# Whole four-layer hybrid block (gated delta rule, expert mixture, causal attention, expert mixture) with hand-placed semaphores and instruction lists recorded per engine

A Trainium2 kernel in raw Bass, reviewed for correctness before it was run.

## The reference

~~~python
import numpy as np
import jax
import jax.numpy as jnp
def _softmax(x, axis=-1):
    return jax.nn.softmax(x, axis=axis)
def _gelu(x):
    return jax.nn.gelu(x, approximate=True)
def _silu(x):
    return jax.nn.silu(x)
def _sigmoid(x):
    return jax.nn.sigmoid(x)
def _layernorm(x, axis=-1, eps=1e-05):
    m = jnp.mean(x, axis=axis, keepdims=True)
    v = jnp.var(x, axis=axis, keepdims=True)
    return (x - m) / jnp.sqrt(v + eps)
def _scatter_add(tgt, idx, src, axis=0):
    return tgt.at[idx].add(src)
def _segment_sum(src, seg, n):
    return jax.ops.segment_sum(src, seg, n)
kernel_name = 'mk_hybrid_d1_jaxref_r4_43a52b'
def setup_inputs(seed: int=0):
    np.random.seed(seed)
    _w = jnp.asarray
    def _L0_attn_a_setup():
        import jax, jax.numpy as jnp
        import numpy as np
        B, S, H_HID, H = (4, 1024, 256, 16)
        D = H_HID // H
        def _gated_deltanet(x, Wq, bq, Wk, bk, Wv, bv, Wbeta, bbeta, Wo, bo):
            batch, seq, _ = x.shape
            q = (x @ Wq + bq).reshape(batch, seq, H, D)
            k = (x @ Wk + bk).reshape(batch, seq, H, D)
            v = (x @ Wv + bv).reshape(batch, seq, H, D)
            k = k / (jnp.linalg.norm(k, axis=-1, keepdims=True) + 1e-06)
            beta = jax.nn.sigmoid(x @ Wbeta + bbeta)[..., None]
            q = jnp.transpose(q, (1, 0, 2, 3))
            k = jnp.transpose(k, (1, 0, 2, 3))
            v = jnp.transpose(v, (1, 0, 2, 3))
            beta = jnp.transpose(beta, (1, 0, 2, 3))
            def _step(Sm, inputs):
                q_t, k_t, v_t, beta_t = inputs
                Sk = jnp.einsum('bhde,bhe->bhd', Sm, k_t)
                delta = v_t - Sk
                Sm = Sm + beta_t[..., None] * jnp.einsum('bhd,bhe->bhde', delta, k_t)
                o_t = jnp.einsum('bhde,bhe->bhd', Sm, q_t)
                return (Sm, o_t)
            S0 = jnp.zeros((batch, H, D, D), dtype=x.dtype)
            _, outputs = jax.lax.scan(_step, S0, (q, k, v, beta))
            outputs = jnp.transpose(outputs, (1, 0, 2, 3)).reshape(batch, seq, H_HID)
            return outputs @ Wo + bo
        key = jax.random.key(seed)
        ks = jax.random.split(key, 12)
        sc = 1.0 / np.sqrt(H_HID)
        return {'x': jax.random.normal(ks[0], (B, S, H_HID), jnp.float32), 'Wq': jax.random.normal(ks[1], (H_HID, H_HID), jnp.float32) * sc, 'bq': jnp.zeros((H_HID,), jnp.float32), 'Wk': jax.random.normal(ks[2], (H_HID, H_HID), jnp.float32) * sc, 'bk': jnp.zeros((H_HID,), jnp.float32), 'Wv': jax.random.normal(ks[3], (H_HID, H_HID), jnp.float32) * sc, 'bv': jnp.zeros((H_HID,), jnp.float32), 'Wbeta': jax.random.normal(ks[4], (H_HID, H), jnp.float32) * sc, 'bbeta': jnp.zeros((H,), jnp.float32), 'Wo': jax.random.normal(ks[5], (H_HID, H_HID), jnp.float32) * sc, 'bo': jnp.zeros((H_HID,), jnp.float32)}
    _L0_attn_a_in = _L0_attn_a_setup()
    def _L0_attn_b_setup():
        import math
        import jax, jax.numpy as jnp
        import numpy as np
        D_MODEL = 256
        N_HEADS = 16
        HEAD_DIM = D_MODEL // N_HEADS
        ROPE_BASE = 10000.0
        EPS = 1e-06
        def rmsnorm(x, w, eps=EPS):
            xf = x.astype(jnp.float32)
            rms = jax.lax.rsqrt(jnp.mean(xf * xf, axis=-1, keepdims=True) + eps)
            return (xf * rms).astype(x.dtype) * w
        def apply_rope(x, cos, sin):
            d2 = x.shape[-1] // 2
            x1, x2 = (x[..., :d2], x[..., d2:])
            c = cos[None, None, :, :]
            s = sin[None, None, :, :]
            return jnp.concatenate([x1 * c - x2 * s, x2 * c + x1 * s], axis=-1)
        key = jax.random.key(seed)
        ks = jax.random.split(key, 7)
        B, T = (2, 512)
        x = jax.random.normal(ks[0], (B, T, D_MODEL), dtype=jnp.float32)
        scale = 1.0 / math.sqrt(D_MODEL)
        Wq = jax.random.normal(ks[1], (D_MODEL, D_MODEL), dtype=jnp.float32) * scale
        Wk = jax.random.normal(ks[2], (D_MODEL, D_MODEL), dtype=jnp.float32) * scale
        Wv = jax.random.normal(ks[3], (D_MODEL, D_MODEL), dtype=jnp.float32) * scale
        Wo = jax.random.normal(ks[4], (D_MODEL, D_MODEL), dtype=jnp.float32) * scale
        q_norm_w = jnp.ones((HEAD_DIM,), dtype=jnp.float32)
        k_norm_w = jnp.ones((HEAD_DIM,), dtype=jnp.float32)
        return {'x': x, 'Wq': Wq, 'Wk': Wk, 'Wv': Wv, 'Wo': Wo, 'q_norm_w': q_norm_w, 'k_norm_w': k_norm_w}
    _L0_attn_b_in = _L0_attn_b_setup()
    def _L0_ffn_setup():
        import jax, jax.numpy as jnp
        import numpy as np
        from jax import lax
        DIM = 256
        INTER = 128
        N_EXPERTS = 16
        TOPK = 4
        ROUTE_SCALE = 2.5
        VOCAB = 8000
        def _silu_and_mul(gu):
            gate, up = jnp.split(gu, 2, axis=-1)
            return jax.nn.silu(gate) * up
        key = jax.random.key(seed)
        ks = jax.random.split(key, 8)
        x = jax.random.normal(ks[0], (2, 128, DIM), dtype=jnp.float32)
        input_ids = jax.random.randint(ks[1], (2, 128), 0, VOCAB)
        s = 0.02
        gate_w = jax.random.normal(ks[2], (N_EXPERTS, DIM), dtype=jnp.float32) * s
        gate_b = jax.random.normal(ks[3], (N_EXPERTS,), dtype=jnp.float32) * s
        w13 = jax.random.normal(ks[4], (N_EXPERTS, 2 * INTER, DIM), dtype=jnp.float32) * s
        w2 = jax.random.normal(ks[5], (N_EXPERTS, DIM, INTER), dtype=jnp.float32) * s
        w13_s = jax.random.normal(ks[6], (2 * INTER, DIM), dtype=jnp.float32) * s
        w2_s = jax.random.normal(ks[7], (DIM, INTER), dtype=jnp.float32) * s
        return {'x': x, 'input_ids': input_ids, 'gate_w': gate_w, 'gate_b': gate_b, 'w13': w13, 'w2': w2, 'w13_s': w13_s, 'w2_s': w2_s}
    _L0_ffn_in = _L0_ffn_setup()
    _d = {'L0_attn_a_x': _L0_attn_a_in['x'], 'L0_attn_a_Wq': _L0_attn_a_in['Wq'], 'L0_attn_a_bq': _L0_attn_a_in['bq'], 'L0_attn_a_Wk': _L0_attn_a_in['Wk'], 'L0_attn_a_bk': _L0_attn_a_in['bk'], 'L0_attn_a_Wv': _L0_attn_a_in['Wv'], 'L0_attn_a_bv': _L0_attn_a_in['bv'], 'L0_attn_a_Wbeta': _L0_attn_a_in['Wbeta'], 'L0_attn_a_bbeta': _L0_attn_a_in['bbeta'], 'L0_attn_a_Wo': _L0_attn_a_in['Wo'], 'L0_attn_a_bo': _L0_attn_a_in['bo'], 'L0_attn_b_Wq': _L0_attn_b_in['Wq'], 'L0_attn_b_Wk': _L0_attn_b_in['Wk'], 'L0_attn_b_Wv': _L0_attn_b_in['Wv'], 'L0_attn_b_Wo': _L0_attn_b_in['Wo'], 'L0_attn_b_q_norm_w': _L0_attn_b_in['q_norm_w'], 'L0_attn_b_k_norm_w': _L0_attn_b_in['k_norm_w'], 'L0_ffn_input_ids': _L0_ffn_in['input_ids'], 'L0_ffn_gate_w': _L0_ffn_in['gate_w'], 'L0_ffn_gate_b': _L0_ffn_in['gate_b'], 'L0_ffn_w13': _L0_ffn_in['w13'], 'L0_ffn_w2': _L0_ffn_in['w2'], 'L0_ffn_w13_s': _L0_ffn_in['w13_s'], 'L0_ffn_w2_s': _L0_ffn_in['w2_s']}
    _x0 = _d['L0_attn_a_x']
    _d['L0_attn_a_x'] = jax.random.normal(jax.random.fold_in(jax.random.key(seed), 1), (16, 512, 256), dtype=_x0.dtype)
    del _x0
    return _d
def reference(L0_attn_a_x, L0_attn_a_Wq, L0_attn_a_bq, L0_attn_a_Wk, L0_attn_a_bk, L0_attn_a_Wv, L0_attn_a_bv, L0_attn_a_Wbeta, L0_attn_a_bbeta, L0_attn_a_Wo, L0_attn_a_bo, L0_attn_b_Wq, L0_attn_b_Wk, L0_attn_b_Wv, L0_attn_b_Wo, L0_attn_b_q_norm_w, L0_attn_b_k_norm_w, L0_ffn_input_ids, L0_ffn_gate_w, L0_ffn_gate_b, L0_ffn_w13, L0_ffn_w2, L0_ffn_w13_s, L0_ffn_w2_s):
    def _L0_attn_a_ref(x, Wq, bq, Wk, bk, Wv, bv, Wbeta, bbeta, Wo, bo):
        import jax, jax.numpy as jnp
        import numpy as np
        B, S, H_HID, H = (4, 1024, 256, 16)
        D = H_HID // H
        def _gated_deltanet(x, Wq, bq, Wk, bk, Wv, bv, Wbeta, bbeta, Wo, bo):
            batch, seq, _ = x.shape
            q = (x @ Wq + bq).reshape(batch, seq, H, D)
            k = (x @ Wk + bk).reshape(batch, seq, H, D)
            v = (x @ Wv + bv).reshape(batch, seq, H, D)
            k = k / (jnp.linalg.norm(k, axis=-1, keepdims=True) + 1e-06)
            beta = jax.nn.sigmoid(x @ Wbeta + bbeta)[..., None]
            q = jnp.transpose(q, (1, 0, 2, 3))
            k = jnp.transpose(k, (1, 0, 2, 3))
            v = jnp.transpose(v, (1, 0, 2, 3))
            beta = jnp.transpose(beta, (1, 0, 2, 3))
            def _step(Sm, inputs):
                q_t, k_t, v_t, beta_t = inputs
                Sk = jnp.einsum('bhde,bhe->bhd', Sm, k_t)
                delta = v_t - Sk
                Sm = Sm + beta_t[..., None] * jnp.einsum('bhd,bhe->bhde', delta, k_t)
                o_t = jnp.einsum('bhde,bhe->bhd', Sm, q_t)
                return (Sm, o_t)
            S0 = jnp.zeros((batch, H, D, D), dtype=x.dtype)
            _, outputs = jax.lax.scan(_step, S0, (q, k, v, beta))
            outputs = jnp.transpose(outputs, (1, 0, 2, 3)).reshape(batch, seq, H_HID)
            return outputs @ Wo + bo
        return _gated_deltanet(x, Wq, bq, Wk, bk, Wv, bv, Wbeta, bbeta, Wo, bo)
    def _L0_attn_b_ref(x, Wq, Wk, Wv, Wo, q_norm_w, k_norm_w):
        import math
        import jax, jax.numpy as jnp
        import numpy as np
        D_MODEL = 256
        N_HEADS = 16
        HEAD_DIM = D_MODEL // N_HEADS
        ROPE_BASE = 10000.0
        EPS = 1e-06
        def rmsnorm(x, w, eps=EPS):
            xf = x.astype(jnp.float32)
            rms = jax.lax.rsqrt(jnp.mean(xf * xf, axis=-1, keepdims=True) + eps)
            return (xf * rms).astype(x.dtype) * w
        def apply_rope(x, cos, sin):
            d2 = x.shape[-1] // 2
            x1, x2 = (x[..., :d2], x[..., d2:])
            c = cos[None, None, :, :]
            s = sin[None, None, :, :]
            return jnp.concatenate([x1 * c - x2 * s, x2 * c + x1 * s], axis=-1)
        B, T, d = x.shape
        H, hd = (N_HEADS, HEAD_DIM)
        q = (x @ Wq).reshape(B, T, H, hd).transpose(0, 2, 1, 3)
        k = (x @ Wk).reshape(B, T, H, hd).transpose(0, 2, 1, 3)
        v = (x @ Wv).reshape(B, T, H, hd).transpose(0, 2, 1, 3)
        q = rmsnorm(q, q_norm_w)
        k = rmsnorm(k, k_norm_w)
        inv_freq = 1.0 / ROPE_BASE ** (jnp.arange(0, hd, 2, dtype=jnp.float32) / hd)
        t = jnp.arange(T, dtype=jnp.float32)
        freqs = jnp.outer(t, inv_freq)
        cos, sin = (jnp.cos(freqs), jnp.sin(freqs))
        q = apply_rope(q, cos, sin)
        k = apply_rope(k, cos, sin)
        scale = 1.0 / math.sqrt(hd)
        attn = jnp.einsum('bhqd,bhkd->bhqk', q, k) * scale
        causal = jnp.triu(jnp.full((T, T), -jnp.inf, dtype=attn.dtype), k=1)
        attn = attn + causal[None, None, :, :]
        attn = jax.nn.softmax(attn, axis=-1)
        out = jnp.einsum('bhqk,bhkd->bhqd', attn, v)
        out = out.transpose(0, 2, 1, 3).reshape(B, T, d)
        return out @ Wo
    def _L0_ffn_ref(x, input_ids, gate_w, gate_b, w13, w2, w13_s, w2_s):
        import jax, jax.numpy as jnp
        import numpy as np
        from jax import lax
        DIM = 256
        INTER = 128
        N_EXPERTS = 16
        TOPK = 4
        ROUTE_SCALE = 2.5
        VOCAB = 8000
        def _silu_and_mul(gu):
            gate, up = jnp.split(gu, 2, axis=-1)
            return jax.nn.silu(gate) * up
        B, S, D = x.shape
        xt = x.reshape(-1, D)
        T = xt.shape[0]
        scores = jax.nn.sigmoid(xt.astype(jnp.float32) @ gate_w.T)
        biased = scores + gate_b
        _, idx = lax.top_k(biased, TOPK)
        w = jnp.take_along_axis(scores, idx, axis=-1)
        w = w / jnp.sum(w, axis=-1, keepdims=True)
        w = w * ROUTE_SCALE
        comb = jnp.zeros((T, N_EXPERTS), jnp.float32)
        comb = comb.at[jnp.arange(T)[:, None], idx].add(w)
        comb = comb.astype(x.dtype)
        def expert_body(y, args):
            w13_e, w2_e, c_e = args
            h = _silu_and_mul(xt @ w13_e.T)
            return (y + c_e[:, None] * (h @ w2_e.T), None)
        y, _ = lax.scan(expert_body, jnp.zeros_like(xt), (w13, w2, comb.T))
        y = y + _silu_and_mul(xt @ w13_s.T) @ w2_s.T
        return y.astype(x.dtype).reshape(B, S, D)
    x = L0_attn_a_x
    x = x + _L0_attn_a_ref(_layernorm(x, axis=-1), L0_attn_a_Wq, L0_attn_a_bq, L0_attn_a_Wk, L0_attn_a_bk, L0_attn_a_Wv, L0_attn_a_bv, L0_attn_a_Wbeta, L0_attn_a_bbeta, L0_attn_a_Wo, L0_attn_a_bo)
    x = x + _L0_ffn_ref(_layernorm(x, axis=-1), L0_ffn_input_ids, L0_ffn_gate_w, L0_ffn_gate_b, L0_ffn_w13, L0_ffn_w2, L0_ffn_w13_s, L0_ffn_w2_s)
    x = x + _L0_attn_b_ref(_layernorm(x, axis=-1), L0_attn_b_Wq, L0_attn_b_Wk, L0_attn_b_Wv, L0_attn_b_Wo, L0_attn_b_q_norm_w, L0_attn_b_k_norm_w)
    x = x + _L0_ffn_ref(_layernorm(x, axis=-1), L0_ffn_input_ids, L0_ffn_gate_w, L0_ffn_gate_b, L0_ffn_w13, L0_ffn_w2, L0_ffn_w13_s, L0_ffn_w2_s)
    return x
_drawn_inputs = setup_inputs
def setup_inputs(seed=0):
    import zlib
    import numpy as np
    out = dict(_drawn_inputs(seed))
    spreads = {'L0_attn_a_bq': (0.0, 0.1),
     'L0_attn_a_bk': (0.0, 0.1),
     'L0_attn_a_bv': (0.0, 0.1),
     'L0_attn_a_bbeta': (0.0, 0.1),
     'L0_attn_a_bo': (0.0, 0.1),
     'L0_attn_b_q_norm_w': (1.0, 0.6),
     'L0_attn_b_k_norm_w': (1.0, 0.6)}
    factors = {'L0_ffn_gate_w': 6.441,
     'L0_ffn_gate_b': 8.0,
     'L0_ffn_w13': 5.396,
     'L0_ffn_w2': 5.378,
     'L0_ffn_w13_s': 6.718,
     'L0_ffn_w2_s': 6.711}
    for name, (base, spread) in spreads.items():
        noise = np.random.default_rng([zlib.crc32(name.encode()), seed]).standard_normal(out[name].shape)
        drawn = base * np.exp(spread * noise) if base else spread * noise
        out[name] = jnp.asarray(drawn.astype(out[name].dtype))
    for name, factor in factors.items():
        out[name] = (out[name] * factor).astype(out[name].dtype)
    return out
~~~

## The kernel

A first version; none has passed the check yet.

The kernel runs the whole block on one core, with one recorded instruction list per engine and one counting semaphore per list. The delta-rule scan keeps all 256 batch-head states in SBUF, folds sqrt(beta) into k and v, and runs on VectorE. The next segment's projections and the previous segment's expert mixture are interleaved with the scan. The second phase runs RoPE attention and the mixture per batch from a DRAM scratch copy. Small rings of SBUF buffers and PSUM banks carry release tokens so that engines overlap.

~~~python
import numpy as np
import concourse.bass as bass
from concourse import mybir
from concourse.alu_op_type import AluOpType as ALU
FP = mybir.dt.float32
BF = mybir.dt.bfloat16
ACT = mybir.ActivationFunctionType
AX = mybir.AxisListType
NB, SEQ, D, H, HD = 16, 512, 256, 16, 16
NQ = SEQ // 128
NE, INTER = 16, 128
NX = NE + 1
BIG = 3.0e38
class Lane:
    def __init__(self, sem):
        self.sem, self.count, self.ops, self.seen = sem, 0, [], {}
    def wait(self, tokens):
        for sem, value in tokens:
            if self.seen.get(sem.name, 0) < value:
                self.seen[sem.name] = value
                self.ops.append(lambda eng, s=sem, v=value: eng.wait_ge(s, v))
    def __call__(self, fn, *tokens):
        self.wait(tokens)
        self.count += 1
        self.ops.append(lambda eng, f=fn, s=self.sem: f(eng).then_inc(s, 1))
        return (self.sem, self.count)
    def quiet(self, fn, *tokens):
        self.wait(tokens)
        self.ops.append(lambda eng, f=fn: f(eng))
    def play(self, eng):
        for op in self.ops:
            op(eng)
class Ring:
    def __init__(self, aps):
        self.aps, self.free, self.at = list(aps), [()] * len(aps), 0
    def get(self):
        n = self.at % len(self.aps)
        self.at += 1
        return n, self.aps[n], self.free[n]
    def put(self, n, *tokens):
        self.free[n] = tokens
def build(nc, T, out):
    def sb(name, shape, dt=FP):
        return nc.alloc_sbuf_tensor(name, shape, dt)
    psum = nc.alloc_psum_tensor("psum", [128, 8, 512], FP)
    x2_dram = nc.dram_tensor("x2_scratch", [NB * SEQ, D], FP, kind="Internal").ap()
    sems = {}
    def sem(name):
        sems[name] = nc.alloc_semaphore(name)
        return sems[name]
    PE, DV, AC, PO = (Lane(sem(n)) for n in ("s_pe", "s_dve", "s_act", "s_pool"))
    SP = Lane(sem("s_sp"))
    dma_sems = {}
    def dma(key, out_ap, in_ap, *tokens):
        if key not in dma_sems:
            dma_sems[key] = [sem("d_" + key), 0]
        s = dma_sems[key]
        s[1] += 16
        SP.quiet(lambda eng, s=s[0]: eng.dma_start(out_ap, in_ap).then_inc(s, 16), *tokens)
        return (s[0], s[1])
    def bc(ap, axis, n):
        u = ap.unsqueeze(axis)
        shape = list(u.shape)
        shape[axis] = n
        return u.broadcast_to(shape)
    def load(name, shape, dt=FP):
        t = sb("w_" + name, shape, dt)
        return t, dma(name, t[tuple(slice(None) for _ in shape)], T[name])
    ident, t_ident = load("ident", [128, 128])
    shared = sb("w_attn", [128, 3120])
    def load_shared(name, at, shape, *tokens):
        n = int(np.prod(shape))
        v = shared[:, at:at + n]
        if len(shape) == 2:
            v = v.rearrange("p (a b) -> p a b", a=shape[0])
        return v, dma(name, v, T[name], *tokens)
    wA, t_wA = load_shared("wA", 0, [2, 784])
    bA, t_bA = load_shared("bA", 1568, [784])
    rows = T["x"].rearrange("(b q p) d -> p b q d", q=NQ, p=128)
    out_rows = out.rearrange("(b q p) d -> p b q d", q=NQ, p=128)
    x2_rows = x2_dram.rearrange("(b q p) d -> p b q d", q=NQ, p=128)
    identb, t_identb = load("identb", [128, 128], BF)
    woA, t_woA = load_shared("woA", 2352, [2, D])
    boA, t_boA = load_shared("boA", 2864, [D])
    gw, t_gw = load("gw", [128, 2, NE])
    gb, t_gb = load("gb", [128, NE])
    sel, t_sel = load("sel", [48, NE], BF)
    w13T, t_w13 = load("w13T", [128, NX, 2, 2 * INTER])
    w2T, t_w2 = load("w2T", [128, NX, D])
    maskb, t_maskb = load("maskb", [128, 128], BF)
    hmask, t_hmask = load("hmask", [128, 8])
    cosT, t_cos = load("cosT", [128, NQ, HD])
    sinT, t_sin = load("sinT", [128, NQ, HD])
    region = sb("region", [128, 26624])
    def part(at, shape):
        n = int(np.prod(shape))
        v = region[:, at:at + n]
        names = " ".join(f"a{i}" for i in range(len(shape)))
        return v.rearrange(f"p ({names}) -> p {names}", **{f"a{i}": s for i, s in enumerate(shape)})
    xblk = Ring([sb(f"xblk{i}", [128, 4, D]) for i in range(1)])
    xnb = Ring([sb(f"xn{i}", [128, D]) for i in range(2)])
    xnT = Ring([sb(f"xnT{i}", [128, 2, 512]) for i in range(2)])
    small = Ring([sb(f"small{i}", [128, 4, 16]) for i in range(2)])
    rout = Ring([sb(f"rout{i}", [128, 4, 136]) for i in range(1)])
    cpart = Ring([sb(f"cpart{i}", [128, 4, 48], BF) for i in range(1)])
    combT = Ring([sb(f"combT{i}", [48, 512], BF) for i in range(2)])
    sil = Ring([sb(f"sil{i}", [128, 512]) for i in range(2)])
    hid = Ring([sb(f"hid{i}", [128, 512]) for i in range(2)])
    halfpow = sb("halfpow", [128, 4])
    t_half = PO(lambda e: e.memset(halfpow[:, :], -0.5))
    misc = Ring([psum[:, i, :] for i in (6, 7)])
    gu = Ring([(psum[:, 2 * i, :], psum[:, 2 * i + 1, :]) for i in range(2)])
    yps = Ring([(psum[:, 4, :], psum[:, 5, :])])
    def layernorm(xt, n, ready):
        i, st, free = small.get()
        toks = []
        for j in range(n):
            a = DV(lambda e, j=j: e.bn_stats(st[:, j, 0:6], xt[:, j, :]), *ready, *free)
            toks.append(DV(lambda e, j=j: e.bn_aggr(st[:, j, 6:8], st[:, j, 0:6]), a))
        a = PO(lambda e: e.tensor_scalar(st[:, 0:n, 8], st[:, 0:n, 7], 1e-5, None, ALU.add), *toks)
        b = PO(lambda e: e.tensor_tensor(st[:, 0:n, 9], st[:, 0:n, 8], halfpow[:, 0:n], ALU.pow), a, t_half)
        c = PO(lambda e: e.tensor_tensor(st[:, 0:n, 10], st[:, 0:n, 6], st[:, 0:n, 9], ALU.mult), b)
        d = PO(lambda e: e.tensor_scalar(st[:, 0:n, 11], st[:, 0:n, 10], -1.0, None, ALU.mult), c)
        return i, st, d
    def normed_T(xt, n, ready):
        si, st, t_st = layernorm(xt, n, ready)
        xi, xT, xfree = xnT.get()
        done = []
        last = None
        for j in range(n):
            ni, xn, nfree = xnb.get()
            t_xn = AC(lambda e, j=j: e.activation(xn[:, :], xt[:, j, :], ACT.Identity, bias=st[:, j, 11:12],
                                                  scale=st[:, j, 9:10]), t_st, *ready, *nfree)
            mi, bank, mfree = misc.get()
            PE.quiet(lambda e: e.transpose(bank[:, 0:128], xn[:, 0:128], ident[:, :]), t_xn, t_ident, *mfree)
            t_tr = PE(lambda e: e.transpose(bank[:, 128:256], xn[:, 128:256], ident[:, :]))
            xnb.put(ni, t_tr)
            t_ev = AC(lambda e, j=j: e.activation(xT[:, :, j * 128:(j + 1) * 128],
                                                  bank[:, 0:256].rearrange("p (k t) -> p k t", k=2), ACT.Copy),
                      t_tr, *xfree)
            misc.put(mi, t_ev)
            done.append(t_ev)
            last = t_xn
        small.put(si, last)
        return xi, xT, done[-1]
    def ffn(xt, ready, finish):
        xi, xT, t_xT = normed_T(xt, 4, ready)
        yield
        mi, bank, mfree = misc.get()
        for j in range(4):
            for k in range(2):
                f = lambda e, j=j, k=k: e.matmul(bank[:, j * NE:(j + 1) * NE], xT[:, k, j * 128:(j + 1) * 128],
                                                 gw[:, k, :], start=(k == 0), stop=(k == 1))
                if (j, k) != (3, 1):
                    PE.quiet(f, t_xT, t_gw, *mfree)
                else:
                    t_lg = PE(f, t_xT, t_gw, *mfree)
        ri, r, rfree = rout.get()
        sc, bi, mr, m8, cb, sm = (r[:, :, 0:16], r[:, :, 16:36], r[:, :, 36:56], r[:, :, 56:64], r[:, :, 64:80],
                                  r[:, :, 80:82])
        lg = bank[:, 0:4 * NE].rearrange("p (j e) -> p j e", e=NE)
        t_sc = AC(lambda e: e.activation(sc, lg, ACT.Sigmoid), t_lg, *rfree)
        misc.put(mi, t_sc)
        t_pad = PO(lambda e: e.memset(bi[:, :, 16:20], BIG), *rfree)
        t_bi = PO(lambda e: e.tensor_tensor(bi[:, :, 0:16], sc, bc(gb[:, :], 1, 4), ALU.add), t_sc, t_gb, t_pad)
        yield
        for j in range(4):
            t_m8 = DV(lambda e, j=j: e.max(m8[:, j, :], bi[:, j, :]), t_bi)
            t_mr = DV(lambda e, j=j: e.match_replace(mr[:, j, :], m8[:, j, :], bi[:, j, :], BIG), t_m8)
        t_ne = DV(lambda e: e.tensor_tensor(cb, mr[:, :, 0:16], bi[:, :, 0:16], ALU.not_equal), t_mr)
        t_cb = DV(lambda e: e.tensor_tensor(cb, cb, sc, ALU.mult), t_ne)
        t_sm = DV(lambda e: e.tensor_reduce(sm[:, :, 0], cb, AX.X, ALU.add), t_cb)
        t_rc = DV(lambda e: e.reciprocal(sm[:, :, 1], sm[:, :, 0]), t_sm)
        c2 = r[:, :, 84:100]
        t_c2 = DV(lambda e: e.tensor_tensor(c2, cb, bc(sm[:, :, 1], 2, NE), ALU.mult), t_rc)
        yield
        ci, cp, cfree = cpart.get()
        c3 = r[:, :, 100:116]
        p0 = PO(lambda e: e.tensor_scalar(c3, c2, 2.5, None, ALU.mult), t_c2)
        p1 = PO(lambda e: e.tensor_copy(cp[:, :, 0:16], c3), p0, *cfree)
        p2 = PO(lambda e: e.tensor_tensor(c2, c3, cp[:, :, 0:16], ALU.subtract), p1)
        p3 = PO(lambda e: e.tensor_copy(cp[:, :, 16:32], c2), p2)
        p4 = PO(lambda e: e.tensor_tensor(c3, c2, cp[:, :, 16:32], ALU.subtract), p3)
        p5 = PO(lambda e: e.tensor_copy(cp[:, :, 32:48], c3), p4)
        rout.put(ri, p5)
        mi, bank, mfree = misc.get()
        bankb = bank.bitcast(BF)
        for j in range(4):
            f = lambda e, j=j: e.transpose(bankb[0:48, j * 128:(j + 1) * 128], cp[:, j, :], identb[:, :])
            if j < 3:
                PE.quiet(f, p5, t_identb, *mfree)
            else:
                t_ct = PE(f)
        cpart.put(ci, t_ct)
        ti, cT, tfree = combT.get()
        t_cT = AC(lambda e: e.activation(cT[:, :], bankb[0:48, 0:512], ACT.Copy), t_ct, *tfree)
        misc.put(mi, t_cT)
        yield
        def up(x):
            gi, (g, u), gfree = gu.get()
            for bankx, m in ((g, 0), (u, 1)):
                for k in range(2):
                    f = lambda e, k=k, m=m, bankx=bankx: e.matmul(bankx, w13T[:, x, k, m * 128:(m + 1) * 128],
                                                                  xT[:, k, :], start=(k == 0), stop=(k == 1))
                    if (m, k) == (1, 1):
                        t_gu = PE(f, t_w13, t_xT, *gfree)
                    else:
                        PE.quiet(f, t_w13, t_xT, *gfree)
            if x < NE:
                mi, bank, mfree = misc.get()
                t_bc = PE(lambda e: e.matmul(bank, sel[:, x:x + 1].broadcast_to([48, 128]), cT[:, :], start=True, stop=True), t_sel, t_cT, *mfree)
            else:
                mi = bank = t_bc = None
            si, s, sfree = sil.get()
            t_s = AC(lambda e: e.activation(s[:, :], g, ACT.Silu), t_gu, *sfree)
            hi, h, hfree = hid.get()
            if x < NE:
                t_m = DV(lambda e: e.tensor_tensor(s[:, :], s[:, :], bank, ALU.mult), t_s, t_bc)
                misc.put(mi, t_m)
            else:
                t_m = t_s
            t_h = DV(lambda e: e.tensor_tensor(h[:, :], s[:, :], u, ALU.mult), t_m, t_gu, *hfree)
            gu.put(gi, t_h)
            sil.put(si, t_h)
            return hi, h, t_h
        yi, ybanks, yfree = yps.get()
        def down(x, hi, h, t_h):
            for j in range(4):
                f = lambda e, j=j: e.matmul(ybanks[j // 2][:, (j % 2) * D:(j % 2 + 1) * D], h[:, j * 128:(j + 1) * 128],
                                            w2T[:, x, :], start=(x == 0 and j % 2 == 0), stop=(x == NX - 1),
                                            skip_group_check=True)
                if j < 3:
                    PE.quiet(f, t_h, t_w2, *yfree)
                else:
                    t_d = PE(f)
            hid.put(hi, t_d)
            return t_d
        prev = None
        for x in range(NX):
            cur = up(x)
            if prev is not None:
                down(x - 1, *prev)
            prev = cur
            yield
        t_y = down(NX - 1, *prev)
        xnT.put(xi, t_y)
        combT.put(ti, t_y)
        for m in range(2):
            xv = xt[:, 2 * m:2 * m + 2, :]
            t_x = DV(lambda e, m=m, xv=xv: e.tensor_tensor(
                xv, ybanks[m].rearrange("p (j d) -> p j d", j=2), xv, ALU.add), t_y)
        yps.put(yi, t_x)
        finish(t_x)
        yield
    kq = part(0, [2, 128, 32])
    vo = part(8192, [2, 128, 16])
    stage = [part(12288 + g * 6144, [3, 16, 128]) for g in range(2)]
    ot = part(24576, [8, D])
    S = sb("S", [128, 2, 16, 16])
    tk = sb("tk", [128, 2, 16, 16])
    tq = sb("tq", [128, 2, 16, 16])
    skb = sb("skb", [128, 2, 16])
    ub = sb("ub", [128, 2, 16])
    otc = Ring([sb(f"otc{i}", [128, 2, 128]) for i in range(2)])
    scale2 = [sb(f"scale{g}", [128, 2, 8, 16]) for g in range(2)]
    state = {"stage_free": [(), ()], "ot_free": (), "kq_free": (), "vo_free": (), "proj": None}
    t_S = DV(lambda e: e.memset(S[:, :, :, :], 0.0))
    def project(q, result):
        for g in range(2):
            st = stage[g]
            sc = scale2[g]
            free = state["stage_free"][g]
            t_last = []
            for b4 in range(2):
                bi, xt, xfree = xblk.get()
                b0 = g * 8 + b4 * 4
                t_x = dma(f"xblk{bi}", xt[:, :, :], rows[:, b0:b0 + 4, q, :], *xfree)
                yield
                xi, xT, t_xT = normed_T(xt, 4, (t_x,))
                xblk.put(bi, t_xT)
                yield
                for j in range(4):
                    b = b4 * 4 + j
                    m0, bk0, f0 = misc.get()
                    m1, bk1, f1 = misc.get()
                    for bk, lo, n, fr in ((bk0, 0, 512, f0), (bk1, 512, 272, f1)):
                        for k in range(2):
                            f = lambda e, k=k, bk=bk, lo=lo, n=n, j=j: e.matmul(
                                bk[:, 0:n], xT[:, k, j * 128:(j + 1) * 128], wA[:, k, lo:lo + n],
                                start=(k == 0), stop=(k == 1))
                            if k == 0:
                                PE.quiet(f, t_xT, t_wA, *fr)
                            else:
                                t_p = PE(f)
                    hv = slice(b * 16, b * 16 + 16)
                    def evac(slot, bk, lo, bo, t_p=t_p, hv=hv):
                        return DV(lambda e: e.tensor_tensor(
                            st[:, slot, :, hv].rearrange("p e h -> p h e"),
                            bk[:, lo:lo + 256].rearrange("p (h e) -> p h e", e=16),
                            bA[:, bo:bo + 256].rearrange("p (h e) -> p h e", e=16), ALU.add), t_p, t_bA, *free)
                    evac(1, bk0, 0, 0)
                    t_a = evac(0, bk0, 256, 256)
                    misc.put(m0, t_a)
                    evac(2, bk1, 0, 512)
                    t_b = DV(lambda e, b=b, bk1=bk1: e.tensor_tensor(sc[:, 0, b, :], bk1[:, 256:272], bA[:, 768:784],
                                                                     ALU.add), t_p, t_bA, *free)
                    misc.put(m1, t_b)
                    t_last = [t_a, t_b]
                    if j == 3:
                        xnT.put(xi, t_p)
                    yield
            t1 = AC(lambda e: e.activation(sc[:, 0, :, :], sc[:, 0, :, :], ACT.Sigmoid), *t_last)
            sq = ot.rearrange("p b (h d) -> p d (b h)", d=16)
            sq = part(24576, [16, 128])
            t2 = PO(lambda e: e.tensor_tensor(sq, st[:, 0, :, :], st[:, 0, :, :], ALU.mult), *t_last, *state["ot_free"])
            flat = sc.rearrange("p a b h -> p a (b h)")
            t3 = DV(lambda e: e.tensor_reduce(flat[:, 1, :], sq.rearrange("p e n -> p n e"), AX.X, ALU.add), t2, *free)
            state["ot_free"] = (t3,)
            yield
            t4 = AC(lambda e: e.activation(sc[:, :, :, :], sc[:, :, :, :], ACT.Sqrt), t1, t3)
            t5 = PO(lambda e: e.tensor_scalar(flat[:, 1, :], flat[:, 1, :], 1e-6, None, ALU.add), t4)
            t6 = DV(lambda e: e.reciprocal(flat[:, 1, :], flat[:, 1, :]), t5)
            t7 = PO(lambda e: e.tensor_tensor(flat[:, 1, :], flat[:, 1, :], flat[:, 0, :], ALU.mult), t6)
            t8 = PO(lambda e: e.tensor_tensor(st[:, 0, :, :], st[:, 0, :, :], bc(flat[:, 1, :], 1, 16), ALU.mult), t7)
            t9 = PO(lambda e: e.tensor_tensor(st[:, 2, :, :], st[:, 2, :, :], bc(flat[:, 0, :], 1, 16), ALU.mult), t4,
                    *t_last)
            result.append((t8, t9))
            yield
    def load_segment(ready):
        n = 0
        toks = []
        for g in range(2):
            for slot in (0, 1, 2):
                for e0 in range(0, 16, 4):
                    mi, bank, mfree = misc.get()
                    for j in range(4):
                        f = lambda e, j=j, g=g, slot=slot, e0=e0: e.transpose(
                            bank[:, j * 128:(j + 1) * 128], stage[g][:, slot, e0 + j, :], ident[:, :])
                        if j < 3:
                            PE.quiet(f, *ready[g], t_ident, *mfree)
                        else:
                            t_tr = PE(f)
                    if slot < 2:
                        dst = kq[:, g, :, slot * 16 + e0:slot * 16 + e0 + 4]
                    else:
                        dst = vo[:, g, :, e0:e0 + 4]
                    src = bank.rearrange("p (e t) -> p t e", e=4)
                    free = state["kq_free"] if slot < 2 else state["vo_free"]
                    if n % 2 == 0:
                        t = AC(lambda e, dst=dst, src=src: e.activation(dst, src, ACT.Copy), t_tr, *free)
                    else:
                        t = DV(lambda e, dst=dst, src=src: e.tensor_copy(dst, src), t_tr, *free)
                    misc.put(mi, t)
                    toks.append(t)
                    n += 1
            state["stage_free"][g] = (t_tr,)
        return toks[-2:]
    def unload(g, t_o):
        toks = []
        for n, d0 in enumerate(range(0, 16, 4)):
            mi, bank, mfree = misc.get()
            for j in range(4):
                f = lambda e, j=j, d0=d0: e.transpose(bank[:, j * 128:(j + 1) * 128], vo[:, g, :, d0 + j], ident[:, :])
                if j < 3:
                    PE.quiet(f, t_o, t_ident, *mfree)
                else:
                    t_tr = PE(f)
            dst = ot.rearrange("p b (h d) -> p (b h) d", d=16)[:, :, d0:d0 + 4]
            src = bank.rearrange("p (d n) -> p n d", d=4)
            if n % 2 == 0:
                t = AC(lambda e, dst=dst, src=src: e.activation(dst, src, ACT.Copy), t_tr, *state["ot_free"])
            else:
                t = DV(lambda e, dst=dst, src=src: e.tensor_copy(dst, src), t_tr, *state["ot_free"])
            misc.put(mi, t)
            toks.append(t)
        return t_tr, toks
    x1 = [sb(f"x1_{i}", [128, 4, D]) for i in range(4)]
    x1_free = [()] * 4
    def project_out(g, q, ready, blocks):
        for b4 in range(2):
            n = g * 2 + b4
            b0 = n * 4
            xt = x1[n]
            t_x = dma(f"x1_{n}", xt[:, :, :], rows[:, b0:b0 + 4, q, :], *x1_free[n])
            t_xb = PO(lambda e, xt=xt: e.tensor_tensor(xt[:, :, :], xt[:, :, :], bc(boA[:, :], 1, 4), ALU.add), t_x, t_boA)
            for j in range(4):
                b = b4 * 4 + j
                mi, bank, mfree = misc.get()
                PE.quiet(lambda e, b=b, bank=bank: e.transpose(bank[:, 0:128], ot[:, b, 0:128], ident[:, :]),
                         *ready, *mfree)
                t_tr = PE(lambda e, b=b, bank=bank: e.transpose(bank[:, 128:256], ot[:, b, 128:256], ident[:, :]))
                oi, oc, ofree = otc.get()
                t_oc = AC(lambda e, oc=oc, bank=bank: e.activation(
                    oc[:, :, :], bank[:, 0:256].rearrange("p (k t) -> p k t", k=2), ACT.Copy), t_tr, *ofree)
                misc.put(mi, t_oc)
                mi, bank, mfree = misc.get()
                PE.quiet(lambda e, oc=oc, bank=bank: e.matmul(bank[:, 0:D], oc[:, 0, :], woA[:, 0, :], start=True,
                                                              stop=False), t_oc, t_woA, *mfree)
                t_w = PE(lambda e, oc=oc, bank=bank: e.matmul(bank[:, 0:D], oc[:, 1, :], woA[:, 1, :], start=False,
                                                              stop=True))
                otc.put(oi, t_w)
                t_a = DV(lambda e, xt=xt, j=j, bank=bank: e.tensor_tensor(xt[:, j, :], bank[:, 0:D], xt[:, j, :],
                                                                          ALU.add), t_w, t_xb)
                misc.put(mi, t_a)
            blocks.append((n, xt, t_a))
            state["ot_free"] = (t_tr,)
    x2_done = {}
    def first_mixture(q, blocks):
        for n, xt, t_a in blocks:
            def finish(t_x, n=n, xt=xt):
                t = dma(f"x2_{n}", x2_rows[:, 4 * n:4 * n + 4, q, :], xt[:, :, :], t_x)
                x1_free[n] = (t,)
                x2_done[(n, q)] = t
            yield from ffn(xt, (t_a,), finish)
    def steps(ready, t_S):
        first = True
        pend = None
        t_add = t_S
        t_q_read = None
        waits = ready
        def read_q(t, t_add):
            a = DV(lambda e: e.tensor_tensor(tq[:, :, :, :], S[:, :, :, :], bc(kq[:, :, t, 16:32], 2, 16), ALU.mult),
                   t_add, *waits, *state.get("tq_free", ()))
            return a
        def out_q(t, a):
            b = DV(lambda e: e.tensor_reduce(vo[:, :, t, :], tq[:, :, :, :], AX.X, ALU.add), a)
            state["tq_free"] = (b,)
            return b
        t_o = None
        for t in range(128):
            a1 = DV(lambda e, t=t: e.tensor_tensor(tk[:, :, :, :], S[:, :, :, :], bc(kq[:, :, t, 0:16], 2, 16), ALU.mult),
                    t_add, *waits)
            aq = read_q(t - 1, t_add) if t else None
            a2 = DV(lambda e: e.tensor_reduce(skb[:, :, :], tk[:, :, :, :], AX.X, ALU.add), a1)
            if t:
                t_o = out_q(t - 1, aq)
            a3 = DV(lambda e, t=t: e.tensor_tensor(ub[:, :, :], vo[:, :, t, :], skb[:, :, :], ALU.subtract), a2)
            a4 = DV(lambda e, t=t: e.tensor_tensor(tk[:, :, :, :], bc(ub[:, :, :], 3, 16), bc(kq[:, :, t, 0:16], 2, 16),
                                                   ALU.mult), a3)
            t_add = DV(lambda e: e.tensor_tensor(S[:, :, :, :], S[:, :, :, :], tk[:, :, :, :], ALU.add), a4,
                       *((aq,) if aq else ()))
            yield None
        aq = read_q(127, t_add)
        t_o = out_q(127, aq)
        state["kq_free"] = (t_o,)
        yield (t_o, t_add)
    def drain(gen):
        for _ in gen:
            pass
    ready = []
    drain(project(0, ready))
    side = iter(())
    for q in range(NQ):
        t_load = load_segment(ready)
        ready = []
        def sides(q=q, side=side, ready=ready):
            if q + 1 < NQ:
                yield from project(q + 1, ready)
            yield from side
        work = sides()
        for got in steps(t_load, t_S):
            if got is None:
                next(work, None)
            else:
                t_o, t_S = got
        drain(work)
        blocks = []
        for g in range(2):
            t_tr, toks = unload(g, t_o)
            project_out(g, q, toks, blocks)
        state["vo_free"] = (t_tr,)
        side = first_mixture(q, blocks)
    drain(side)
    t_free = (PE(lambda e: e.transpose(psum[:, 6, 0:128], ident[:, :], ident[:, :]), *misc.free[0]),
              (DV.sem, DV.count), (AC.sem, AC.count), (PO.sem, PO.count))
    misc.put(0, t_free[0])
    wB, t_wB = load_shared("wB", 0, [2, 768], *t_free)
    woB, t_woB = load_shared("woB", 1536, [2, D], *t_free)
    nw, t_nw = load_shared("nw", 2048, [512], *t_free)
    nws, t_nws = load_shared("nws", 2560, [512], *t_free)
    cw = part(0, [NQ, 32, 16])
    sw = part(2048, [NQ, 32, 16])
    qTm = part(4096, [16, 512])
    kT = part(12288, [2, 512])
    vb = part(13312, [NQ, D])
    P = Ring([part(14336 + i * 1024, [2, 512]) for i in range(2)])
    PT = Ring([part(16384 + i * 2048, [4, 512]) for i in range(2)])
    qn = Ring([part(20480 + i * 512, [512]) for i in range(1)])
    ra = part(20992, [512])
    rb = part(21504, [512])
    ob = part(22016, [4, D])
    oT = part(23040, [4, 512])
    rs = part(25088, [NQ, 16])
    rms = part(25152, [NQ, 32])
    nmx = Ring([part(25280 + i * 2, [2]) for i in range(2)])
    t_cw = PO(lambda e: e.tensor_tensor(cw, bc(cosT[:, :, :], 2, 32),
                                        bc(nw[:, :].rearrange("p (s e) -> p s e", e=16), 1, NQ), ALU.mult),
              t_cos, t_nw, *t_free)
    t_sw = PO(lambda e: e.tensor_tensor(sw, bc(sinT[:, :, :], 2, 32),
                                        bc(nws[:, :].rearrange("p (s e) -> p s e", e=16), 1, NQ), ALU.mult),
              t_sin, t_nws, *t_free)
    qk_raw = part(25296, [512])
    sbank = Ring([(psum[:, 2 * i:2 * i + 2, :]) for i in range(2)])
    tbank = Ring([psum[:, 4, :]])
    obank = Ring([psum[:, 5, :]])
    for rg, src in ((sbank, gu), (tbank, yps), (obank, yps)):
        for i in range(len(rg.aps)):
            rg.put(i, *t_free)
    att = {"qk_free": t_free, "v_free": t_free, "ob_free": t_free, "oT_free": t_free, "ra": t_free, "rs": t_free,
           "raw": t_free}
    def attention(b, xt, t_x):
        xi, xT, t_xT = normed_T(xt, 4, (t_x,))
        toks = []
        for j in range(NQ):
            m0, bk0, f0 = misc.get()
            m1, bk1, f1 = misc.get()
            for bk, lo, n, fr in ((bk0, 0, 512, f0), (bk1, 512, 256, f1)):
                for k in range(2):
                    f = lambda e, k=k, bk=bk, lo=lo, n=n, j=j: e.matmul(
                        bk[:, 0:n], xT[:, k, j * 128:(j + 1) * 128], wB[:, k, lo:lo + n], start=(k == 0), stop=(k == 1))
                    if k == 0:
                        PE.quiet(f, t_xT, t_wB, *fr)
                    else:
                        t_p = PE(f)
            if j == NQ - 1:
                xnT.put(xi, t_p)
            t_v = AC(lambda e, j=j, bk1=bk1: e.activation(vb[:, j, :], bk1[:, 0:D], ACT.Copy), t_p, *att["v_free"])
            misc.put(m1, t_v)
            t_sq = AC(lambda e, bk0=bk0: e.activation(ra, bk0, ACT.Square), t_p, *att["ra"])
            t_rd = DV(lambda e, j=j: e.tensor_reduce(rms[:, j, :], ra.rearrange("p (s e) -> p s e", e=16), AX.X, ALU.add),
                      t_sq)
            t_m = DV(lambda e, j=j: e.tensor_scalar(rms[:, j, :], rms[:, j, :], 1.0 / HD, 1e-6, ALU.mult, ALU.add), t_rd)
            t_rt = AC(lambda e, j=j: e.activation(rms[:, j, :], rms[:, j, :], ACT.Sqrt), t_m)
            t_rr = DV(lambda e, j=j: e.reciprocal(rms[:, j, :], rms[:, j, :]), t_rt)
            qi, qv, qfree = qn.get()
            t_qn = DV(lambda e, j=j, bk0=bk0, qv=qv: e.tensor_tensor(
                qv.rearrange("p (s e) -> p s e", e=16), bk0.rearrange("p (s e) -> p s e", e=16),
                bc(rms[:, j, :], 2, 16), ALU.mult), t_rr, *qfree, *att["raw"])
            misc.put(m0, t_qn)
            qs = qv.rearrange("p (s a e) -> p s a e", a=2, e=8)
            t_a = PO(lambda e, j=j, qv=qv: e.tensor_tensor(ra, qv, cw[:, j, :, :].rearrange("p s e -> p (s e)"), ALU.mult),
                     t_qn, t_cw, t_rd)
            rbv = rb.rearrange("p (s a e) -> p s a e", a=2, e=8)
            swv = sw[:, j, :, :].rearrange("p s (a e) -> p s a e", a=2)
            for a in range(2):
                t_b = PO(lambda e, a=a, qs=qs, rbv=rbv, swv=swv: e.tensor_tensor(
                    rbv[:, :, a, :], qs[:, :, 1 - a, :], swv[:, :, a, :], ALU.mult), t_qn, t_sw, *att["ra"])
            t_c = PO(lambda e: e.tensor_tensor(qk_raw, ra, rb, ALU.add), t_a, t_b, *att["raw"])
            qn.put(qi, t_b)
            att["ra"] = (t_c,)
            mi, bank, mfree = misc.get()
            for c in range(4):
                f = lambda e, c=c, bank=bank: e.transpose(bank[:, c * 128:(c + 1) * 128], qk_raw[:, c * 128:(c + 1) * 128],
                                                          ident[:, :])
                if c < 3:
                    PE.quiet(f, t_c, *mfree)
                else:
                    t_tr = PE(f)
            att["raw"] = (t_tr,)
            for c in range(2):
                src = bank[:, c * 128:(c + 1) * 128]
                t_e = DV(lambda e, c=c, j=j, src=src: e.tensor_tensor(
                    qTm[:, 8 * c:8 * c + 8, j * 128:(j + 1) * 128], bc(src, 1, 8), bc(hmask[:, :], 2, 128), ALU.mult),
                    t_tr, t_hmask, *att["qk_free"])
            t_k = AC(lambda e, j=j, bank=bank: e.activation(
                kT[:, :, j * 128:(j + 1) * 128], bank[:, 256:512].rearrange("p (c t) -> p c t", c=2), ACT.Copy),
                t_e, *att["qk_free"])
            misc.put(mi, t_k)
            toks = [t_e, t_k, t_v]
        t_qkv = toks
        units = [(hg, qt) for hg in range(4) for qt in range(NQ)]
        rs_toks = []
        obuf = {}
        def scores(hg, qt):
            n = (qt + 1) * 128
            pi, pt, pfree = PT.get()
            t_ev = None
            for pair in range(2):
                si, sp, sfree = sbank.get()
                for a in range(2):
                    h = hg * 4 + pair * 2 + a
                    PE.quiet(lambda e, a=a, h=h, sp=sp: e.matmul(sp[:, a, 0:n], qTm[:, h, qt * 128:(qt + 1) * 128],
                                                                 kT[:, h // 8, 0:n], start=True, stop=False,
                                                                 skip_group_check=True), *t_qkv, *sfree)
                    t_s = PE(lambda e, a=a, sp=sp: e.matmul(sp[:, a, qt * 128:n], identb[:, :], maskb[:, :], start=False,
                                                            stop=True, skip_group_check=True), t_maskb, t_identb)
                ni, nm, nfree = nmx.get()
                t_mx = DV(lambda e, sp=sp, nm=nm: e.tensor_reduce(nm, sp[:, :, 0:n], AX.X, ALU.max), t_s, *nfree)
                t_nm = PO(lambda e, nm=nm: e.tensor_scalar(nm, nm, -0.25, None, ALU.mult), t_mx)
                ppi, pv, ppfree = P.get()
                for a in range(2):
                    h = hg * 4 + pair * 2 + a
                    t_e = AC(lambda e, a=a, h=h, sp=sp, pv=pv, nm=nm: e.activation(
                        pv[:, a, 0:n], sp[:, a, 0:n], ACT.Exp, bias=nm[:, a:a + 1], scale=0.25,
                        accum_out=rs[:, qt, h:h + 1]), t_nm, *ppfree, *att["rs"])
                sbank.put(si, t_e)
                nmx.put(ni, t_e)
                rs_toks.append(t_e)
                for a in range(2):
                    ti, tb, tfree = tbank.get()
                    for kt in range(qt + 1):
                        f = lambda e, a=a, kt=kt, pv=pv, tb=tb: e.transpose(
                            tb[:, kt * 128:(kt + 1) * 128], pv[:, a, kt * 128:(kt + 1) * 128], ident[:, :])
                        if kt < qt:
                            PE.quiet(f, t_e, *tfree)
                        else:
                            t_tr = PE(f, t_e, *tfree)
                    dst = pt[:, pair * 2 + a, 0:n]
                    if a == 0:
                        t_ev = AC(lambda e, dst=dst, tb=tb: e.activation(dst, tb[:, 0:n], ACT.Copy), t_tr, *pfree)
                        first = t_ev
                    else:
                        t_ev = DV(lambda e, dst=dst, tb=tb: e.tensor_copy(dst, tb[:, 0:n]), t_tr, *pfree)
                    tbank.put(ti, t_ev)
                P.put(ppi, t_tr)
            return pi, pt, (first, t_ev)
        def values(hg, qt, pi, pt, t_pt):
            if qt == 0:
                obuf[hg] = obank.get()
            oi, o, ofree = obuf[hg]
            for kt in range(qt + 1):
                for a in range(4):
                    h = hg * 4 + a
                    f = lambda e, kt=kt, a=a, h=h, o=o: e.matmul(
                        o[32 * a:32 * a + 16, qt * 128:(qt + 1) * 128], vb[:, kt, h * 16:h * 16 + 16],
                        pt[:, a, kt * 128:(kt + 1) * 128], start=(kt == 0), stop=(kt == qt), skip_group_check=True)
                    if (kt, a) == (qt, 3):
                        t_o = PE(f, *t_pt, *ofree)
                    else:
                        PE.quiet(f, *t_pt, *ofree)
            PT.put(pi, t_o)
            if qt == NQ - 1:
                t_ot = None
                for a in range(4):
                    t_ot = AC(lambda e, a=a, o=o, hg=hg: e.activation(oT[32 * a:32 * a + 16, hg, :], o[32 * a:32 * a + 16, :],
                                                                      ACT.Copy), t_o, *att["oT_free"])
                obank.put(oi, t_ot)
                return t_ot
        prev = None
        t_oT = []
        for u in units:
            cur = scores(*u)
            if prev is not None:
                t = values(*prev)
                if t:
                    t_oT.append(t)
            prev = (*u, *cur)
            yield
        t_oT.append(values(*prev))
        att["qk_free"] = att["v_free"] = ((PE.sem, PE.count),)
        t_rc = DV(lambda e: e.reciprocal(rs, rs), *rs_toks)
        for j in range(NQ):
            mi, bank, mfree = misc.get()
            for hg in range(4):
                f = lambda e, hg=hg, j=j, bank=bank: e.transpose(bank[:, hg * 128:(hg + 1) * 128],
                                                                 oT[:, hg, j * 128:(j + 1) * 128], ident[:, :])
                if hg < 3:
                    PE.quiet(f, *t_oT, *mfree)
                else:
                    t_tr = PE(f)
            t_n = DV(lambda e, j=j, bank=bank: e.tensor_tensor(
                ob[:, j, :].rearrange("p (h d) -> p h d", d=16),
                bank.rearrange("p (h d) -> p h d", d=32)[:, :, 0:16], bc(rs[:, j, :], 2, 16), ALU.mult),
                t_tr, t_rc, *att["ob_free"])
            misc.put(mi, t_n)
            mi, bank, mfree = misc.get()
            PE.quiet(lambda e, j=j, bank=bank: e.transpose(bank[:, 0:128], ob[:, j, 0:128], ident[:, :]), t_n, *mfree)
            t_t2 = PE(lambda e, j=j, bank=bank: e.transpose(bank[:, 128:256], ob[:, j, 128:256], ident[:, :]))
            oi, oc, ofree = otc.get()
            t_oc = AC(lambda e, oc=oc, bank=bank: e.activation(
                oc[:, :, :], bank[:, 0:256].rearrange("p (k t) -> p k t", k=2), ACT.Copy), t_t2, *ofree)
            misc.put(mi, t_oc)
            mi, bank, mfree = misc.get()
            PE.quiet(lambda e, oc=oc, bank=bank: e.matmul(bank[:, 0:D], oc[:, 0, :], woB[:, 0, :], start=True, stop=False),
                     t_oc, t_woB, *mfree)
            t_w = PE(lambda e, oc=oc, bank=bank: e.matmul(bank[:, 0:D], oc[:, 1, :], woB[:, 1, :], start=False, stop=True))
            otc.put(oi, t_w)
            t_a = DV(lambda e, j=j, bank=bank: e.tensor_tensor(xt[:, j, :], bank[:, 0:D], xt[:, j, :], ALU.add), t_w, t_x)
            misc.put(mi, t_a)
        att["oT_free"] = (t_tr,)
        att["ob_free"] = (t_t2,)
        att["rs"] = (t_n,)
        t_att.append(t_a)
        yield
    t_free2 = t_free
    t_z = PO(lambda e: e.memset(oT, 0.0), *t_free)
    att["oT_free"] = (t_z,)
    outs = []
    pending_out = {}
    for b in range(NB):
        n = b % 4
        xt = x1[n]
        t_x = dma(f"x1_{n}", xt[:, :, :], x2_rows[:, b, :, :], *x1_free[n], *(x2_done[(b // 4, q)] for q in range(NQ)))
        t_att = []
        drain(attention(b, xt, t_x))
        t_b = ((PE.sem, PE.count), (DV.sem, DV.count), (AC.sem, AC.count))
        for i in range(2):
            gu.put(i, *t_b)
        yps.put(0, *t_b)
        def finish(t_xo, b=b, n=n, xt=xt):
            t = dma(f"x2_{n}", out_rows[:, b, :, :], xt[:, :, :], t_xo)
            x1_free[n] = (t,)
            outs.append(t)
        drain(ffn(xt, (t_att[-1],), finish))
        t_b = ((PE.sem, PE.count), (DV.sem, DV.count), (AC.sem, AC.count))
        for rg in (sbank, tbank, obank):
            for i in range(len(rg.aps)):
                rg.put(i, *t_b)
    SP.wait(outs)
    with nc.Block() as block:
        block.sync(SP.play)
        block.tensor(PE.play)
        block.vector(DV.play)
        block.scalar(AC.play)
        block.gpsimd(PO.play)
def constants():
    import ml_dtypes
    bf16 = ml_dtypes.bfloat16
    c = {"ident": np.eye(128, dtype=np.float32), "identb": np.eye(128, dtype=np.float32).astype(bf16)}
    c["sel"] = np.tile(np.eye(NE, dtype=np.float32), (3, 1)).astype(bf16)
    q, k = np.arange(128)[:, None], np.arange(128)[None, :]
    c["maskb"] = np.where(k > q, np.float32(-1e38), np.float32(0)).astype(bf16)
    c["hmask"] = (np.arange(128)[:, None] // 16 == np.arange(8)[None, :]).astype(np.float32)
    inv = (np.float32(1.0) / np.power(np.float32(10000.0), np.arange(0, HD, 2, dtype=np.float32) / np.float32(HD)))
    fr = np.outer(np.arange(SEQ, dtype=np.float32), inv.astype(np.float32)).astype(np.float32)
    cos, sin = np.cos(fr), np.sin(fr)
    lay = lambda a: np.ascontiguousarray(a.reshape(NQ, 128, HD).transpose(1, 0, 2)).astype(np.float32)
    c["cosT"] = lay(np.concatenate([cos, cos], 1))
    c["sinT"] = lay(np.concatenate([-sin, sin], 1))
    return c
def kernel(**inputs):
    import concourse.bacc as bacc
    from concourse.bass_utils import run_bass_kernel_spmd
    I = {k: np.asarray(v) for k, v in inputs.items()}
    a, b, f = (lambda n: I["L0_attn_a_" + n]), (lambda n: I["L0_attn_b_" + n]), (lambda n: I["L0_ffn_" + n])
    chan = lambda w: np.ascontiguousarray(w.reshape(2, 128, -1).transpose(1, 0, 2))
    every = lambda v: np.ascontiguousarray(np.broadcast_to(v[None, :], (128, v.shape[0])))
    arrays = constants()
    arrays["x"] = np.ascontiguousarray(a("x").reshape(NB * SEQ, D))
    arrays["wA"] = chan(np.concatenate([a("Wq"), a("Wk"), a("Wv"), a("Wbeta")], axis=1))
    arrays["bA"] = every(np.concatenate([a("bq"), a("bk"), a("bv"), a("bbeta")]))
    arrays["woA"] = chan(a("Wo"))
    arrays["boA"] = every(a("bo"))
    arrays["wB"] = chan(np.concatenate([b("Wq"), b("Wk"), b("Wv")], axis=1))
    arrays["woB"] = chan(b("Wo"))
    qw, kw = b("q_norm_w"), b("k_norm_w")
    swap = lambda w: np.concatenate([w[HD // 2:], w[:HD // 2]])
    arrays["nw"] = every(np.concatenate([qw] * H + [kw] * H))
    arrays["nws"] = every(np.concatenate([swap(qw)] * H + [swap(kw)] * H))
    arrays["gw"] = chan(np.ascontiguousarray(f("gate_w").T))
    arrays["gb"] = every(f("gate_b"))
    w13 = np.concatenate([f("w13"), f("w13_s")[None]], axis=0)
    w2 = np.concatenate([f("w2"), f("w2_s")[None]], axis=0)
    arrays["w13T"] = np.ascontiguousarray(w13.transpose(2, 0, 1).reshape(2, 128, NX, 2 * INTER).transpose(1, 2, 0, 3))
    arrays["w2T"] = np.ascontiguousarray(w2.transpose(2, 0, 1))
    nc = bacc.Bacc("TRN2", target_bir_lowering=False, num_devices=1, dynamic_dma_scratch_size=1024)
    T = {k: nc.dram_tensor("in_" + k, v.shape, mybir.dt.from_np(v.dtype), kind="ExternalInput").ap()
         for k, v in arrays.items()}
    out = nc.dram_tensor("out", (NB * SEQ, D), FP, kind="ExternalOutput").ap()
    build(nc, T, out)
    r = run_bass_kernel_spmd(nc, [{"in_" + k: v for k, v in arrays.items()}], core_ids=[0])
    return r.results[0]["out"].reshape(NB, SEQ, D)
~~~

## The check

The check is the build for the chip, then a run in the instruction-level simulator with its race detector on. The run must end, and the outputs must be finite and agree with the reference within bounds. The ways it can end:

A. it passes
B. a data race: two accesses to the same memory (SBUF, PSUM or DRAM) that nothing orders, a PSUM bank conflict among them
C. a semaphore race: a wait that different increments can meet, or an increment or clear that is not ordered with a wait and can change what the wait sees
D. deadlock or hang: instructions wait on each other for ever, whether the build finds the cycle, the simulator stops, or the run times out
E. NaN or inf turns up in an output or on the way
F. wrong values: finite, but they differ from the reference by more than the check allows
G. a read of memory that was never written or still holds another tile's data, or an access out of bounds
H. the build refuses the kernel: no space, an operand or instruction that the hardware rules do not allow, or a check of the builder such as low-precision accumulation
I. the chip stops the program with an error

## The review, before the run

**Least trusted: when the recorded lambdas read their variables.** `Lane.__call__` only does `self.ops.append(lambda eng, f=fn, ...)`. Every `fn` runs later, in `play`, after `build` has recorded everything. A name not bound as a default therefore has the last value its enclosing frame gave it. Waits and ring bookkeeping are evaluated at record time, so operands and tokens can disagree.

`project` binds `k, bk, lo, n, j` in its matmul lambda, but not `xT`.
- `xnT` has two slots, and one `project` call takes slots 0, 1, 0, 1. At replay every projection matmul of that call reads slot 1.
- The first block's `normed_T` writes slot 0 through its own local `xT`. PE waits for that `t_xT` and then reads `xnT1`.
- Nothing has written `xnT1` yet. The second block's AC evacuations wait for PE transposes queued behind these matmuls.
- So this is not a race. It is an ordered read of never-written SBUF, which the simulator holds as NaN, at the kernel's first projection.

`st` and `sc` in the same generator are also unbound, including inside `evac`. Both trips of `g` write `stage[1]` and `scale2[1]`. `stage[0]` is never written, yet `load_segment` binds `g=g` and transposes `stage[0]`. That is a second never-written read.

`load_segment` and `unload` leave `bank` unbound, while `src` is computed at record time.
- The first `load_segment` takes misc gets 48 to 71. All its transposes land in the last one, slot 1 (bank 7), while evacuations alternate between banks 6 and 7.
- Its first transpose waits for slot 0's token, `t_a`. The later DV reads of bank 7 (`evac(2, bk1, ...)` and `t_b`) are not waited for.
- At n=2, PE waits for AC's n=0 copy but not DV's n=1 copy out of bank 7. This is a real race on one bank, which the Trainium skill's PSUM page lists as a collision. It comes after the first bad read.

`ffn` rebinds `bank` between the router logits and the combT transposes. The logits matmuls go to the second bank, while `lg` views the first. Values would be wrong there too.

**Late binding that happens to be harmless.** `normed_T` leaves `xn` and `bank` unbound, so all four trips share one buffer and one bank. AC's queue holds `t_xn(j)`, then `t_ev(j)` waiting for PE, then `t_xn(j+1)`, so the trips serialise. Bank 7's earlier DV readers precede the new `bn_stats`, which feed PO, AC and then PE. `up` and `down` use per-call locals.

**Checked and found sound:**
- Scan: a1, a2, a3, a4 and `t_add` each wait for their producer; `aq` guards the S update; `tq_free` guards tq.
- Waits: every token is recorded before its use, so record order is a valid schedule. No deadlock.
- DMA semaphores: one per key, 16 per transfer, each reuse ordered after the previous transfer.
- SBUF: about 227,536 bytes per partition plus 1,024 of scratch, against 229,376. Tight, but it fits.
- `region` parts do not overlap within a phase, except that `sq` shares `ot`'s words, ordered by `state["ot_free"]`: the first ends at 26,624 words, the second at 25,808.
- Mixture accumulation: `start` only for even j at x=0. The odd half finds its bits clear and overwrites, as the same PSUM page allows.
- Algebra: sqrt(beta) on both k and v gives beta·(v − Sk)kᵀ. Four BIG pads make max8 a top-4.
- Finite constants (3e38, −1e38) avoid deliberate infinities.

**Build doubts:** `ALU.pow` in a GpSimd `tensor_tensor`, matmul outputs starting at partition 96, and the zero-step stationary operand. None is clearly refused.

The remaining doubt is the label. The earliest fault in time is the matmul on unwritten `xnT1`. It may be reported as an uninitialised read or as a NaN. If the simulator lets the NaN flow on, the bank 7 race comes next.

A 1%, B 22%, C 1%, D 1%, E 25%, F 3%, G 38%, H 8%, I 1%

Forecast: G.

## The result

The version read memory that it had not written, or went out of bounds.

~~~text
RuntimeError: Attempt to read data for sbuf tensor xnT1 (id: 23) accessed memory that's uninitialized
~~~

## The repair

A later version passed the same check. Against the failing version:

~~~diff
--- before.py
+++ after.py
@@ -1,3 +1,4 @@
+from types import CellType, FunctionType
 import numpy as np
 import concourse.bass as bass
 from concourse import mybir
@@ -11,6 +12,9 @@
 NE, INTER = 16, 128
 NX = NE + 1
 BIG = 3.0e38
+def bound(fn):
+    cells = tuple(CellType(c.cell_contents) for c in fn.__closure__ or ())
+    return FunctionType(fn.__code__, fn.__globals__, fn.__name__, fn.__defaults__, cells)
 class Lane:
     def __init__(self, sem):
         self.sem, self.count, self.ops, self.seen = sem, 0, [], {}
@@ -22,11 +26,11 @@
     def __call__(self, fn, *tokens):
         self.wait(tokens)
         self.count += 1
-        self.ops.append(lambda eng, f=fn, s=self.sem: f(eng).then_inc(s, 1))
+        self.ops.append(lambda eng, f=bound(fn), s=self.sem: f(eng).then_inc(s, 1))
         return (self.sem, self.count)
     def quiet(self, fn, *tokens):
         self.wait(tokens)
-        self.ops.append(lambda eng, f=fn: f(eng))
+        self.ops.append(lambda eng, f=bound(fn): f(eng))
     def play(self, eng):
         for op in self.ops:
             op(eng)
~~~

## Which parts matter

Each of these was run through the same check:

- only the part of the repair at lines 1 to 1 (from `import numpy as np`) of the failing version: read memory that it had not written, or went out of bounds, as before
- the repair without its part at lines 25 to 25 (from `self.ops.append(lambda eng, f=fn, s=self.sem: f(eng).then_inc(s, 1))`) of the failing version: read memory that it had not written, or went out of bounds ("RuntimeError: Attempt to read data for psum tensor psum (id: 1) accessed memory that's partially uninitialized")
- the repair without its part at lines 29 to 29 (from `self.ops.append(lambda eng, f=fn: f(eng))`) of the failing version: read memory that it had not written, or went out of bounds ("RuntimeError: Attempt to read data for psum tensor psum (id: 1) accessed memory that's partially uninitialized")

## Why

The fault is when the recorded instructions read their operands. `Lane.__call__` stores `f=fn` and `Lane.quiet` stores `f=fn`. Both run `f(eng)` only in `play`, after `build` has recorded the whole kernel. A name that a lambda does not bind as a default is looked up at that late moment, and then has the last value its enclosing frame gave it. Tokens and ring slots are taken at record time, so they can describe other buffers than the operands do.

The line that the tool hits is the projection matmul in `project`. Its lambda binds `k=k, bk=bk, lo=lo, n=n, j=j`, but not `xT`.

- `drain(project(0, ready))` runs alone and takes four `xnT` slots, one per block: 0, 1, 0, 1. Its `xT` ends on slot 1, the tensor `xnT1`.
- PE's queue starts with the first block's 8 transposes (four trips of two). Then come 16 projection matmuls (four `j`, two banks, two `k`). After those come the second block's transposes.
- The first block's evacuations write `xnT0`, because `xT` inside `normed_T` is local to that call.
- The first projection matmul waits for `t_xT` and `t_wA`, then reads `xnT1`. The first writes to `xnT1` are the second block's evacuations. They wait for transposes queued behind this matmul, so no timing can bring them earlier.

The wait is met, and the buffer read is not the one it covers. That is the message: `sbuf tensor xnT1` is uninitialized.

The repair adds `bound`, which rebuilds the function with fresh cells holding the present contents. Applying it in both recording methods freezes every free name at record time. Operands and tokens then come from the same moment. This cures the fault: the recorded operands change, and the later version passes the whole check, agreement with the reference included. The kernel's other unbound names, such as `st` and `sc` in `project` and `bank` in `load_segment`, are frozen by the same two lines.

The runs of parts show that both lines are needed. In `normed_T` the failing version is consistent by luck: its four lambdas leave whichever of `xn` and `bank` they use unbound, so these names resolve to `xn1` and bank 7 throughout. Freezing one method only splits them:

- Without the line in `__call__`, trip 0's `quiet` transpose writes columns 0:128 of bank 6. The counted transpose writes columns 128:256 of bank 7, and the evacuation reads columns 0:256 of bank 7.
- Without the line in `quiet`, the `quiet` transpose writes bank 7. The counted transpose and the evacuation use bank 6.

Either way the first evacuation reads 256 columns of which 128 are written, which fits "psum ... partially uninitialized". The tool names no instruction, so this site is derived from the code.

The import alone changes nothing, as its run shows. It only supplies names that `bound` uses, and the two edited calls need `bound` to exist.

The evidence leaves two things open. In both half repairs the `quiet` transpose of trip 0 also reads an `xn` buffer that nothing has written, `xn0` in one and `xn1` in the other. The tool named PSUM instead, and nothing shown says why. The later faults of the failing version, such as the never-written `stage[0]` and the crossed banks in `load_segment`, were not reached in any run.

## On a chip

Yes, it would do harm: the wrong operand is in the emitted instruction itself, so the first projections would multiply whatever bytes `xnT1` happened to hold, and `load_segment` would transpose a `stage[0]` that is never filled. This rests on the code; no run on a chip is shown.

## The review in hindsight

The review named the fault, the line and the tensor, and forecast the right letter. The deciding step was to ask when a recorded lambda reads its names: "A name not bound as a default therefore has the last value its enclosing frame gave it." It then counted the ring slots 0, 1, 0, 1 and showed that the writers of `xnT1` wait for PE transposes queued behind the reader, which ruled out a race.

Its finding that unbound names in `normed_T` do no harm also held. The failing run got past that function's first call, the only one it shows, and the half repairs, which break its consistency, stop on PSUM.

The `stage[0]` read and the bank 7 race that it predicted come later, and no run reached them. Its doubts about the build, such as `ALU.pow` and outputs starting at partition 96, were not borne out by the check: the repaired version keeps those lines and passes. There is no real flaw in the reasoning. The 25% kept for a NaN reflected doubt about how the tool would label the same event.

## What to carry to other kernels

When a kernel records closures and plays them later, list the free names of each lambda and check whether its frame rebinds any of them before replay; the tokens may be right while the operand is another slot. Count ring slots to find the value each name ends on. Freeze names in the recorder, and in every recording method: the runs above show that freezing one of two methods only moves the failure. A site where all unbound names end on the same slot can run consistently by luck and break once part of it is fixed.
